# A change to a kernel

A Trainium2 kernel in raw Bass for eight cores. Each change is traced through the code before it is run; then its result is given, and at the end why.

## The inputs

From the reference program:

~~~python
kernel_name = 'mk_seq_postln_d1_jaxref_1024_870cd1'
~~~

The reference program's inputs, by name, type and shape, before any split over the cores:

~~~text
L0_attn_x: float32 [16, 4096, 1024]
L0_attn_Wq: float32 [1024, 1024]
L0_attn_bq: float32 [1024]
L0_attn_Wk: float32 [1024, 1024]
L0_attn_bk: float32 [1024]
L0_attn_Wv: float32 [1024, 1024]
L0_attn_bv: float32 [1024]
L0_attn_Wo: float32 [1024, 1024]
L0_attn_bo: float32 [1024]
L0_ffn_W: float32 [1024, 1024]
L0_ffn_b: float32 [1024]
L0_ffn_V_r: float32 [1024, 32]
L0_ffn_C: float32 [1024, 32]
~~~

## The kernel

This version passes the check below. Parts that the changes do not touch are left out, as marked.

~~~python
import numpy as np
from contextlib import ExitStack
import concourse.bass as bass
import concourse.mybir as mybir
from concourse.bass_utils import run_bass_kernel_spmd
F32 = mybir.dt.float32
BF16 = mybir.dt.bfloat16
AF = mybir.ActivationFunctionType
ALU = mybir.AluOpType
D = 1024
NCH = 8
H = 16
W = 128
WPS = 32
STW = 4
EPS = 1e-5
NEG = -1.0e30
NP = 3
NT = 4
NM = 8
NR = 5
def build_program(n_windows=64):
    assert n_windows % STW == 0
    NW = n_windows
    NST = NW // STW
    TOK = NW * W
    nc = bass.Bass("TRN2", target_bir_lowering=False)
    x_h = nc.dram_tensor("x", [TOK, D], F32, kind="ExternalInput").ap()
    xt_h = nc.dram_tensor("xt", [NST, 128, NCH, STW * W], F32, kind="ExternalInput").ap()
    wq_h = nc.dram_tensor("Wq", [D, D], F32, kind="ExternalInput").ap()
    wk_h = nc.dram_tensor("Wk", [D, D], F32, kind="ExternalInput").ap()
    wv_h = nc.dram_tensor("Wv", [D, D], F32, kind="ExternalInput").ap()
    wo_h = nc.dram_tensor("Wo", [D, D], F32, kind="ExternalInput").ap()
    wft_h = nc.dram_tensor("WfT", [D, D], F32, kind="ExternalInput").ap()
    bq_h = nc.dram_tensor("bq", [128, NCH], F32, kind="ExternalInput").ap()
    bk_h = nc.dram_tensor("bk", [128, NCH], F32, kind="ExternalInput").ap()
    bv_h = nc.dram_tensor("bv", [128, NCH], F32, kind="ExternalInput").ap()
    bo_h = nc.dram_tensor("bo", [D], F32, kind="ExternalInput").ap()
    bf_h = nc.dram_tensor("bf", [D], F32, kind="ExternalInput").ap()
    vrt_h = nc.dram_tensor("VrT", [32, D], F32, kind="ExternalInput").ap()
    ct_h = nc.dram_tensor("CT", [32, D], F32, kind="ExternalInput").ap()
    out_h = nc.dram_tensor("out", [TOK, D], F32, kind="ExternalOutput").ap()
    ctx = ExitStack()
    def S(*a):
        return ctx.enter_context(nc.sbuf_tensor(*a))
    def P(*a):
        return ctx.enter_context(nc.psum_tensor(*a))
    def sem(name):
        return ctx.enter_context(nc.semaphore(name))
# ... lines 50 to 53 left out
    wt = S("wt", [128, NCH, D], BF16)
# ... lines 55 to 61 left out
    xT = S("xT", [128, 2, NCH, STW * W], BF16)
    qT = S("qT", [128, 2, NCH, STW * W], BF16)
    kT = S("kT", [128, NCH, 2 * STW * W], BF16)
    v_sb = S("v_sb", [128, 2 * STW, D], BF16)
    ms = S("ms", [128, NM, 2 * W], F32)
    pr = S("pr", [128, NP, D], BF16)
    pT = S("pT", [128, NT, NCH, W], BF16)
    ao = S("ao", [128, D], BF16)
    aoT = S("aoT", [128, NCH, W], BF16)
    bo_bc = S("bo_bc", [128, D], F32)
    x2b = S("x2b", [128, D], BF16)
    x2T = S("x2T", [128, NCH, W], BF16)
    res = S("res", [128, NR, D], F32)
    mneg = S("mneg", [128, 2, H], F32)
    sums = S("sums", [128, 2, H], F32)
    rec = S("rec", [128, 2, H], F32)
    bst = S("bst", [128, 2, 2, 2, 6], F32)
    mv = S("mv", [128, 2, 2, 2], F32)
    negm = S("negm", [128, 2, 2, 1], F32)
    lnv = S("lnv", [128, 2, 2, 1], F32)
    rstd = S("rstd", [128, 2, 2, 1], F32)
    nmr = S("nmr", [128, 2, 2, 1], F32)
    raw = [w[:].rearrange("p c f -> p (c f)").bitcast(F32)[:, i * D:(i + 1) * D]
           for w in (wt, wo) for i in range(4)]
    ct = xT[0:32, 0, 4:6, :].rearrange("p c f -> p (c f)")
    vrt = xT[0:32, 0, 6:8, :].rearrange("p c f -> p (c f)")
    bvx = x2T
    wf_st = [v_sb[:, i:i + 2, :].rearrange("p a f -> p (a f)").bitcast(F32) for i in (4, 6)]
    wf_st += [res[:, 3, :], res[:, 4, :]]
    dn = [P(f"dn{i}", [128, 512], F32) for i in range(4)]
    sh = [P(f"sh{i}", [128, 512], F32) for i in range(4)]
    all8 = dn + sh
    s_const = sem("s_const")
    s_zero = sem("s_zero")
    s_bias = sem("s_bias")
    s_raw = [sem(f"s_raw{i}") for i in range(8)]
    s_ca = sem("s_ca")
    s_cd = sem("s_cd")
    s_cp = sem("s_cp")
    s_p = sem("s_p")
    s_pa = sem("s_pa")
    s_pd = sem("s_pd")
    s_cv = sem("s_cv")
    s_bf = sem("s_bf")
    s_bo = sem("s_bo")
# ... lines 107 to 109 left out
    s_dense = sem("s_dense")
# ... lines 111 to 123 left out
    s_x2t = sem("s_x2t")
    s_x2 = sem("s_x2")
    s_y1p = sem("s_y1p")
    s_y2p = sem("s_y2p")
    s_out = sem("s_out")
    s_res = [sem(f"s_res{i}") for i in range(NR)]
    s_st = [sem(f"s_st{i}") for i in range(NR)]
    def first(w):
        return w % WPS == 0
    chunks = []
# ... lines 134 to 137 left out
    place = {c: i for i, c in enumerate(chunks)}
    def home(i):
        return i % 8 if i < 28 else i % 4
    def landed(i):
        return 16 * (i // 8 + 1 if i < 28 else 4 + (i - 28) // 4 + 1)
    def cast_from(i):
        kind, c = chunks[i]
        if kind in "xy":
            return xt_h["xy".index(kind), :, 2 * c:2 * c + 2, :].rearrange("p c f -> p (c f)")
        return {"q": wq_h, "k": wk_h, "v": wv_h, "o": wo_h}[kind][c * 128:(c + 1) * 128, :]
    def cast_to(i):
        kind, c = chunks[i]
        if kind in "xy":
            return xT[:, "xy".index(kind), 2 * c:2 * c + 2, :].rearrange("p c f -> p (c f)")
        return {"q": wq, "k": wk, "v": wv, "o": wo}[kind][:, c, :]
    def wait_cast(e, i):
        if i >= 28:
            e.wait_ge(s_cp, i - 27)
        else:
            e.wait_ge(s_cd if i % 2 == 0 else s_ca, i // 2 + 1)
    def quad_banks(j):
        return sh[0:2] if j in (0, 3) else sh[2:4]
    number, evicted_by, nth = {}, {}, {}
    by_number = []
    def count(g, engine):
        number[g] = len(by_number)
        by_number.append(g)
        evicted_by[g] = engine
        nth[g] = 1 + sum(1 for o in by_number[:-1] if evicted_by[o] is engine)
    def qkv_group(st, i):
        if i < 16:
            return ("QK"[i % 2], st, i // 2)
        return ("V", st, (i - 16) // 2, (i - 16) % 2)
    def qkv_groups(s, a, b):
        st = s // STW + 1
        if st >= NST:
            return []
        return [qkv_group(st, 6 * (s % STW) + i) for i in range(a, b)]
    def fold_chunks(s, place):
        return {(1, 3): [0], (1, 4): [1], (1, 5): [2], (1, 6): [3],
                (2, 1): [4], (2, 2): [5], (2, 3): [6], (2, 4): [7]}.get((s, place), [])
    def wo_first(s):
        return s >= NW - STW
    def count_qkv(g):
        count(g, "DVE" if g[0] == "K" or (g[0] == "V" and g[3] == 1) else "ACT")
    def count_fold(s, place):
        for c in fold_chunks(s, place):
            count(("E", c, 0), "DVE")
            count(("E", c, 1), "DVE")
    for s in range(NW + 2):
        for g in qkv_groups(s, 0, 2):
# ... lines 189 to 193 left out
        for g in qkv_groups(s, 3, 4):
            count_qkv(g)
        count_fold(s, 3)
        for g in qkv_groups(s, 4, 6):
            count_qkv(g)
        count_fold(s, 4)
        if s >= 2 and not wo_first(s):
            count(("WF", s - 2, 0), "DVE")
            count(("WF", s - 2, 1), "DVE")
        count_fold(s, 5)
        if s == 1:
            count(("B", 0), "DVE")
            count(("B", 1), "DVE")
        if 1 <= s <= NW:
            count(("WO", s - 1, 0), "DVE")
            count(("WO", s - 1, 1), "DVE")
        if s >= 2 and wo_first(s):
            count(("WF", s - 2, 0), "DVE")
            count(("WF", s - 2, 1), "DVE")
        count_fold(s, 6)
    with ctx:
        block = ctx.enter_context(nc.Block())
        @block.sync
        def _(e):
            def load_chunk(i):
                if i >= 5:
                    e.wait_ge(s_raw[home(i - 5)], landed(i - 5))
                if i >= 28:
                    wait_cast(e, i - 4)
                elif i >= 8:
                    wait_cast(e, i - 8)
                e.dma_start(out=raw[home(i)], in_=cast_from(i)).then_inc(s_raw[home(i)], 16)
            for i in range(36):
                load_chunk(i)
                if i == 9:
                    for src, dst in [(bq_h, bqc), (bk_h, bkc), (bv_h, bvc)]:
                        e.dma_start(out=dst[:], in_=src[:, :]).then_inc(s_bias, 16)
            e.dma_start(out=res[:, 0, :], in_=x_h[0:W, :]).then_inc(s_res[0], 16)
            e.dma_start(out=bo_bc[:], in_=bo_h.rearrange("(o f) -> o f", o=1).broadcast_to([128, D])
                        ).then_inc(s_bo, 16)
            def load_wf(c):
                if c >= 4:
                    e.wait_ge(s_dd, nth["E", c - 4, 1])
                e.dma_start(out=wf_st[c % 4], in_=wft_h[c * 128:(c + 1) * 128, :]).then_inc(s_wf[c % 4], 16)
            def transpose_p(n):
                e.wait_ge(s_e, 4 * (n + 1))
                if n >= NT:
                    e.wait_ge(s_av, (n - NT) // 2 + 1)
                e.dma_start_transpose(pT[:, n % NT], pr[:, n % NP, :]).then_inc(s_pt[n % NT], 16)
            def transpose_x2(w):
                e.wait_ge(s_x2b, w + 1)
                if w >= 1:
                    e.wait_ge(s_dense, number["WF", w - 1, 1] + 1)
                e.dma_start_transpose(x2T[:], x2b[:]).then_inc(s_x2t, 16)
            for s in range(NW + 3):
                if s >= 3:
                    w = s - 3
                    e.wait_ge(s_out, w + 1)
                    e.dma_start(out=out_h[w * W:(w + 1) * W, :], in_=res[:, w % NR, :]
                                ).then_inc(s_st[w % NR], 16)
                if 2 <= s <= NW + 1 and not wo_first(s - 1):
                    transpose_x2(s - 2)
                if s == 2:
                    load_wf(6)
                    load_wf(7)
                if s < NW:
                    transpose_p(4 * s)
                if s == 0:
                    load_chunk(36)
                    load_chunk(37)
                if 1 <= s <= NW:
                    w = s - 1
                    e.wait_ge(s_ao, 2 * w + 2)
                    if w >= 1:
                        e.wait_ge(s_dense, number["WO", w - 1, 1] + 1)
                    e.dma_start_transpose(aoT[:], ao[:]).then_inc(s_aot, 16)
                if s < NW:
                    transpose_p(4 * s + 1)
                if s == 0:
                    load_chunk(38)
                    load_chunk(39)
                if s + 1 < NW:
                    w = s + 1
                    if w >= NR:
                        e.wait_ge(s_st[w % NR], 16 * (w // NR))
                    elif w >= 3:
                        e.wait_ge(s_dd, nth["E", w + 3, 1])
                    e.dma_start(out=res[:, w % NR, :], in_=x_h[w * W:(w + 1) * W, :]
                                ).then_inc(s_res[w % NR], 16)
                if s < NW:
                    transpose_p(4 * s + 2)
                if s == 1:
                    load_wf(4)
                if s < NW:
                    transpose_p(4 * s + 3)
                if s == 0:
                    for c in range(4):
                        load_wf(c)
                if s == 1:
                    load_wf(5)
                if 1 <= s <= NW and wo_first(s):
                    transpose_x2(s - 1)
            for i in range(NR):
                e.wait_ge(s_st[i], 16 * ((NW - 1 - i) // NR + 1))
        @block.tensor
        def _(e):
            def free_bank(g):
                n = number[g]
                if n >= 4:
                    o = by_number[n - 4]
                    e.wait_ge(s_da if evicted_by[o] == "ACT" else s_dd, nth[o])
                return dn[n % 4]
            def project_q(st, co):
                bank = free_bank(("Q", st, co))
                for ci in range(NCH):
                    t = e.matmul(bank[:], wq[:, ci, co * 128:(co + 1) * 128], xT[:, st % 2, ci, :],
                                 start=(ci == 0), stop=(ci == NCH - 1))
                t.then_inc(s_dense, 1)
            def project_k(st, co):
                bank = free_bank(("K", st, co))
                for ci in range(NCH):
                    t = e.matmul(bank[:], wk[:, ci, co * 128:(co + 1) * 128], xT[:, st % 2, ci, :],
                                 start=(ci == 0), stop=(ci == NCH - 1))
                t.then_inc(s_dense, 1)
            def project_v(st, tc, half):
                bank = free_bank(("V", st, tc, half))
                for ci in range(NCH):
                    t = e.matmul(bank[:], xT[:, st % 2, ci, tc * W:(tc + 1) * W],
                                 wv[:, ci, half * 512:(half + 1) * 512],
                                 start=(ci == 0), stop=(ci == NCH - 1))
                t.then_inc(s_dense, 1)
            def project(s, a, b):
                for g in qkv_groups(s, a, b):
                    if s % STW == 0 and a == 0 and g[0] == "Q":
                        if g[1] == 1:
                            wait_cast(e, place["y", 3])
                        else:
                            e.wait_ge(s_xt[g[1] % 2], 64 * ((g[1] - 2) // 2 + 1))
                    if g[0] == "Q":
                        project_q(g[1], g[2])
                    elif g[0] == "K":
                        project_k(g[1], g[2])
                    else:
                        project_v(g[1], g[2], g[3])
            def fold(s, place):
                for c in fold_chunks(s, place):
                    if c == 0:
                        e.wait_ge(s_cv, 32)
                    for half in range(2):
                        bank = free_bank(("E", c, half))
                        e.matmul(bank[:], vrt[:, c * 128:(c + 1) * 128],
                                 ct[:, half * 512:(half + 1) * 512], start=True, stop=True
                                 ).then_inc(s_dense, 1)
            def scores(w, j):
                sc = quad_banks(j)
                if w % STW == 0 and w > 0 and j == 0:
                    e.wait_ge(s_da, nth["Q", w // STW, NCH - 1])
                    e.wait_ge(s_dd, nth["K", w // STW, NCH - 1])
                if w == 0 and j == 0:
                    e.wait_ge(s_pa, 12)
                    e.wait_ge(s_pd, 12)
                if j == 0 and w > 0:
                    e.wait_ge(s_t, H * w)
                elif j == 2:
                    e.wait_ge(s_t, H * w + 8)
                elif j == 3 and w > 0:
                    e.wait_ge(s_ao, 2 * w)
                elif j == 3:
                    e.wait_ge(s_t, 4)
                for hp in range(2):
                    co = 2 * j + hp
                    at = 256 * hp
                    cur = (w % 8) * W
                    for r in range(2):
                        rows = slice(64 * r, 64 * r + 64)
                        q_sl = qT[rows, (w // STW) % 2, co, (w % STW) * W:(w % STW + 1) * W]
                        if first(w):
                            e.matmul(sc[r][:, at + W:at + 2 * W], q_sl, kT[rows, co, cur:cur + W],
                                     start=True, stop=True).then_inc(s_s, 1)
                        elif w % 8 == 0:
                            e.matmul(sc[r][:, at:at + W], q_sl, kT[rows, co, 7 * W:8 * W],
                                     start=True, stop=True)
                            e.matmul(sc[r][:, at + W:at + 2 * W], q_sl, kT[rows, co, cur:cur + W],
                                     start=True, stop=True).then_inc(s_s, 1)
                        else:
                            e.matmul(sc[r][:, at:at + 2 * W], q_sl, kT[rows, co, cur - W:cur + W],
                                     start=True, stop=True).then_inc(s_s, 1)
            def attend(w):
                e.wait_ge(s_t, H * (w + 1) + 4 if w + 1 < NW else H * NW)
                if w % STW == 0 and w > 0:
                    e.wait_ge(s_da, nth["V", w // STW, 3, 0])
                    e.wait_ge(s_dd, nth["V", w // STW, 3, 1])
                for b in range(2):
                    for j in range(2 * b, 2 * b + 2):
# ... lines 388 to 400 left out
            def ffn(w):
                if w == 0:
                    e.wait_ge(s_dd, nth["E", 7, 1])
                e.wait_ge(s_x2t, 16 * (w + 1))
                for half in range(2):
                    bank = free_bank(("WF", w, half))
                    for ci in range(NCH):
                        t = e.matmul(bank[:], x2T[:, ci, :], wt[:, ci, half * 512:(half + 1) * 512],
                                     start=(ci == 0), stop=(ci == NCH - 1))
                    t.then_inc(s_dense, 1)
            def out_proj(w):
                e.wait_ge(s_aot, 16 * (w + 1))
                for half in range(2):
                    bank = free_bank(("WO", w, half))
                    for ci in range(NCH):
                        t = e.matmul(bank[:], aoT[:, ci, :], wo[:, ci, half * 512:(half + 1) * 512],
                                     start=(ci == 0), stop=(ci == NCH - 1))
                    t.then_inc(s_dense, 1)
            for m in range(3):
                for ci in range(NCH):
                    if m == 0 and ci % 2 == 0:
                        wait_cast(e, place["x", ci // 2])
                    wait_cast(e, place["qkv"[m], ci])
                    for b in range(8):
                        if m > 0 and ci == 0:
                            e.wait_ge(s_pa if b % 2 == 0 else s_pd, 4 * (m - 1) + b // 2 + 1)
                        if m < 2:
                            t = e.matmul(all8[b][:], (wq, wk)[m][:, ci, b * 128:(b + 1) * 128],
# ... lines 429 to 434 left out
                        if ci == NCH - 1:
                            t.then_inc(s_p, 1)
            for s in range(NW + 2):
                if s < NW:
# ... lines 439 to 447 left out
                fold(s, 3)
                if s < NW:
                    scores(s, 2)
                    scores(s, 3)
                project(s, 4, 6)
                fold(s, 4)
                if s >= 2 and not wo_first(s):
                    ffn(s - 2)
                fold(s, 5)
                if s == 1:
                    e.wait_ge(s_bvx, 1)
                    wait_cast(e, place["o", 7])
                    for half in range(2):
                        bank = free_bank(("B", half))
                        for ci in range(NCH):
                            t = e.matmul(bank[:], bvx[:, ci, :], wo[:, ci, half * 512:(half + 1) * 512],
                                         start=(ci == 0), stop=(ci == NCH - 1))
                        t.then_inc(s_dense, 1)
                if 1 <= s <= NW:
                    out_proj(s - 1)
                if s >= 2 and wo_first(s):
                    ffn(s - 2)
                fold(s, 6)
        @block.scalar
        def _(e):
            def evict_q(st, co):
                g = ("Q", st, co)
                e.wait_ge(s_dense, number[g] + 1)
                e.activation(qT[:, st % 2, co, :], dn[number[g] % 4][:], AF.Identity,
                             bias=bqc[:, co:co + 1], scale=1.0).then_inc(s_da, 1)
            def evict_v(st, tc):
                g = ("V", st, tc, 0)
                e.wait_ge(s_dense, number[g] + 1)
                e.copy(v_sb[:, (st * STW + tc) % 8, 0:512], dn[number[g] % 4][:]).then_inc(s_da, 1)
            def evict_first(m):
                for b in range(0, 8, 2):
                    e.wait_ge(s_p, 8 * m + b + 1)
                    if m == 0:
                        if b == 0:
                            e.wait_ge(s_bias, 48)
                        e.activation(qT[:, 0, b, :], all8[b][:], AF.Identity, bias=bqc[:, b:b + 1],
                                     scale=1.0).then_inc(s_pa, 1)
                    elif m == 1:
                        e.activation(kT[:, b, 0:STW * W], all8[b][:], AF.Identity,
                                     bias=bkc[:, b:b + 1], scale=1.0).then_inc(s_pa, 1)
                    else:
                        e.copy(v_sb[:, b // 2, 0:512], all8[b][:]).then_inc(s_pa, 1)
            def evict(s, a, b):
                for g in qkv_groups(s, a, b):
                    if g[0] == "Q":
                        evict_q(g[1], g[2])
                    elif g[0] == "V" and g[3] == 0:
                        evict_v(g[1], g[2])
            def exps(w, j):
                n = 4 * w + j
                lo = W if first(w) else 0
                if n >= NP:
                    m = n - NP
                    e.wait_ge(s_pt[m % NT], 16 * (m // NT + 1))
                if j == 0 and w >= 2:
                    e.wait_ge(s_rec, w - 1)
                for hh in range(4):
                    h = 4 * j + hh
                    i = H * w + h
                    e.wait_ge(s_t, i + 1)
                    e.activation(pr[:, n % NP, 256 * hh + lo:256 * hh + 256], ms[:, i % NM, lo:2 * W],
                                 AF.Exp, bias=mneg[:, w % 2, h:h + 1], scale=-1.0,
                                 accum_out=sums[:, w % 2, h:h + 1]).then_inc(s_e, 1)
            def norm_factors(k, w, s_read, read):
                p = w % 2
                if w >= 2:
                    e.wait_ge(s_read, read)
                e.wait_ge(s_bn[k], 4 * w + 3)
                e.activation(lnv[:, k, p, :], mv[:, k, p, 1:2], AF.Ln, bias=eps_c[:], scale=1.0
                             ).then_inc(s_rs[k], 1)
                e.wait_ge(s_rs[k], 3 * w + 1)
                e.activation(rstd[:, k, p, :], lnv[:, k, p, :], AF.Exp, scale=-0.5).then_inc(s_rs[k], 1)
                e.wait_ge(s_rs[k], 3 * w + 2)
                e.wait_ge(s_bn[k], 4 * w + 4)
                e.activation(nmr[:, k, p, :], negm[:, k, p, :], AF.Identity, scale=rstd[:, k, p, :]
                             ).then_inc(s_rs[k], 1)
            def first_norm(w):
                norm_factors(0, w, s_x2, w - 1)
                if w >= 1:
                    e.wait_ge(s_x2t, 16 * w)
                e.wait_ge(s_rs[0], 3 * w + 3)
                e.activation(x2b[:], res[:, w % NR, :], AF.Identity, bias=nmr[:, 0, w % 2, :],
                             scale=rstd[:, 0, w % 2, :]).then_inc(s_x2b, 1)
            for i in range(1, 28, 2):
                e.wait_ge(s_raw[home(i)], landed(i))
                e.copy(cast_to(i), raw[home(i)]).then_inc(s_ca, 1)
                if chunks[i] == ("k", 1):
                    evict_first(0)
                if chunks[i] == ("v", 1):
                    evict_first(1)
            evict_first(2)
            e.wait_ge(s_const, 2)
            e.wait_ge(s_zero, 1)
            for s in range(NW + 2):
                if 2 <= s <= NW + 1 and not wo_first(s - 1):
                    first_norm(s - 2)
                if s < NW:
                    exps(s, 0)
                evict(s, 0, 2)
                if s < NW:
                    exps(s, 1)
                evict(s, 2, 4)
                if s < NW:
                    exps(s, 2)
                evict(s, 4, 6)
                if s < NW:
                    exps(s, 3)
                if 1 <= s <= NW and wo_first(s):
                    first_norm(s - 1)
                if s >= 2:
                    norm_factors(1, s - 2, s_out, s - 3)
        @block.vector
        def _(e):
            def evict_k(st, co):
                g = ("K", st, co)
                at = (st % 2) * STW * W
                e.wait_ge(s_dense, number[g] + 1)
                e.tensor_scalar(out=kT[:, co, at:at + STW * W], in0=dn[number[g] % 4][:],
                                scalar1=bkc[:, co:co + 1], scalar2=None, op0=ALU.add
                                ).then_inc(s_dd, 1)
            def evict_v(st, tc):
                g = ("V", st, tc, 1)
                e.wait_ge(s_dense, number[g] + 1)
                e.tensor_copy(out=v_sb[:, (st * STW + tc) % 8, 512:1024], in_=dn[number[g] % 4][:]
                              ).then_inc(s_dd, 1)
            def evict(s, a, b):
                for g in qkv_groups(s, a, b):
                    if g[0] == "K":
                        evict_k(g[1], g[2])
                    elif g[0] == "V" and g[3] == 1:
                        evict_v(g[1], g[2])
            def evict_first(m):
                for b in range(1, 8, 2):
                    e.wait_ge(s_p, 8 * m + b + 1)
                    if m == 0:
                        if b == 1:
                            e.wait_ge(s_bias, 48)
                        e.tensor_scalar(out=qT[:, 0, b, :], in0=all8[b][:], scalar1=bqc[:, b:b + 1],
                                        scalar2=None, op0=ALU.add).then_inc(s_pd, 1)
                    elif m == 1:
                        e.tensor_scalar(out=kT[:, b, 0:STW * W], in0=all8[b][:],
                                        scalar1=bkc[:, b:b + 1], scalar2=None, op0=ALU.add
                                        ).then_inc(s_pd, 1)
                    else:
                        e.tensor_copy(out=v_sb[:, b // 2, 512:1024], in_=all8[b][:]).then_inc(s_pd, 1)
            def fold(s, place):
                for c in fold_chunks(s, place):
                    if c == 0:
                        e.wait_ge(s_cp, 12)
                    e.wait_ge(s_wf[c % 4], 16 * (c // 4 + 1))
                    for half in range(2):
                        g = ("E", c, half)
                        hs = slice(half * 512, (half + 1) * 512)
                        e.wait_ge(s_dense, number[g] + 1)
                        e.tensor_tensor(out=wt[:, c, hs], in0=dn[number[g] % 4][:],
                                        in1=wf_st[c % 4][:, hs], op=ALU.add).then_inc(s_dd, 1)
            def mask_max(w, j):
                n = 4 * w + j
                lo = W if first(w) else 0
                e.wait_ge(s_s, 4 * n + 4)
                for hh in range(4):
                    h = 4 * j + hh
                    i = H * w + h
                    if i >= NM:
                        e.wait_ge(s_e, i - NM + 1)
                    at = 256 * (hh // 2)
                    e.tensor_tensor_reduce(
                        out=ms[:, i % NM, lo:2 * W], in0=quad_banks(j)[hh % 2][:, at + lo:at + 2 * W],
                        in1=mask[:, lo:2 * W], scale=-0.125, scalar=3.0e38, op0=ALU.add, op1=ALU.min,
                        accum_out=mneg[:, w % 2, h:h + 1]).then_inc(s_t, 1)
            def normalise(w):
# ... lines 624 to 628 left out
                for b in range(2):
                    e.wait_ge(s_av, 2 * w + b + 1)
                    e.tensor_tensor(
# ... lines 632 to 634 left out
                        op=ALU.mult).then_inc(s_ao, 1)
            def add_and_stats(k, w, kind, s_pre):
                p = w % 2
                y = res[:, w % NR, :]
                e.wait_ge(s_pre, w + 1)
                for half in range(2):
                    g = (kind, w, half)
                    hs = slice(half * 512, (half + 1) * 512)
                    e.wait_ge(s_dense, number[g] + 1)
                    e.scalar_tensor_tensor(out=y[:, hs], in0=dn[number[g] % 4][:], scalar=1.0,
                                           in1=y[:, hs], op0=ALU.mult, op1=ALU.add).then_inc(s_dd, 1)
                for half in range(2):
                    e.wait_ge(s_dd, nth[kind, w, half])
                    e.bn_stats(bst[:, k, p, half, :], y[:, half * 512:(half + 1) * 512]
                               ).then_inc(s_bn[k], 1)
                e.wait_ge(s_bn[k], 4 * w + 2)
                if w >= 2:
                    e.wait_ge(s_rs[k], 3 * (w - 2) + 3)
                e.bn_aggr(mv[:, k, p, :], bst[:, k, p, :, :]).then_inc(s_bn[k], 1)
                e.wait_ge(s_bn[k], 4 * w + 3)
                e.tensor_scalar(out=negm[:, k, p, :], in0=mv[:, k, p, 0:1], scalar1=-1.0, scalar2=None,
                                op0=ALU.mult).then_inc(s_bn[k], 1)
            for i in range(0, 28, 2):
                e.wait_ge(s_raw[home(i)], landed(i))
                e.tensor_copy(out=cast_to(i), in_=raw[home(i)]).then_inc(s_cd, 1)
                if chunks[i] == ("q", 6):
                    e.memset(pr[:], 0.0).then_inc(s_zero, 1)
                    e.wait_ge(s_bias, 48)
                    e.tensor_copy(out=bvx[:], in_=bvc[:].unsqueeze(2).broadcast_to([128, NCH, W])
                                  ).then_inc(s_bvx, 1)
                if chunks[i] == ("k", 0):
                    evict_first(0)
                if chunks[i] == ("v", 0):
                    evict_first(1)
            evict_first(2)
            e.wait_ge(s_const, 3)
            for s in range(NW + 2):
                if s < NW:
                    mask_max(s, 0)
                    mask_max(s, 1)
                evict(s, 0, 2)
# ... lines 676 to 680 left out
                fold(s, 3)
                if s < NW:
                    mask_max(s, 2)
                    mask_max(s, 3)
                evict(s, 4, 6)
                fold(s, 4)
                if s >= 2 and not wo_first(s):
                    add_and_stats(1, s - 2, "WF", s_y2p)
                fold(s, 5)
                if s == 1:
                    e.wait_ge(s_bo, 16)
                    for half in range(2):
                        g = ("B", half)
                        hs = slice(half * 512, (half + 1) * 512)
                        e.wait_ge(s_dense, number[g] + 1)
                        e.tensor_tensor(out=bcomb_bc[:, hs], in0=dn[number[g] % 4][:],
                                        in1=bo_bc[:, hs], op=ALU.add).then_inc(s_dd, 1)
                if 1 <= s <= NW:
                    add_and_stats(0, s - 1, "WO", s_y1p)
                if s >= 2 and wo_first(s):
                    add_and_stats(1, s - 2, "WF", s_y2p)
                fold(s, 6)
        @block.gpsimd
        def _(e):
            e.memset(mask[:], 0.0).then_inc(s_const, 1)
            e.memset(eps_c[:], EPS).then_inc(s_const, 1)
            e.wait_ge(s_const, 2)
            e.affine_select(out=mask[:, W:2 * W], in_=mask[:, W:2 * W], compare_op=ALU.is_ge, fill=NEG,
                            base=0, pattern=[[-1, 128]], channel_multiplier=1).then_inc(s_const, 1)
            for i in range(28, 40):
                if chunks[i] == ("o", 0):
                    wait_cast(e, place["v", 2])
                    wait_cast(e, place["v", 3])
                e.wait_ge(s_raw[home(i)], landed(i))
                e.tensor_copy(out=cast_to(i), in_=raw[home(i)]).then_inc(s_cp, 1)
            e.wait_ge(s_p, 24)
            e.dma_start(out=ct, in_=ct_h[:, :]).then_inc(s_cv, 16)
            e.dma_start(out=vrt, in_=vrt_h[:, :]).then_inc(s_cv, 16)
            e.dma_start(out=bffn_bc[:], in_=bf_h.rearrange("(o f) -> o f", o=1).broadcast_to([128, D])
                        ).then_inc(s_bf, 16)
            def load_x(st, i):
                e.dma_start(out=xT[:, st % 2, 2 * i:2 * i + 2, :], in_=xt_h[st, :, 2 * i:2 * i + 2, :]
                            ).then_inc(s_xt[st % 2], 16)
            def second_input(w):
                y = res[:, w % NR, :]
                e.wait_ge(s_x2b, w + 1)
                e.tensor_scalar(out=y, in0=y, scalar1=rstd[:, 0, w % 2, :], scalar2=nmr[:, 0, w % 2, :],
                                op0=ALU.mult, op1=ALU.add).then_inc(s_x2, 1)
                e.wait_ge(s_x2, w + 1)
                e.tensor_tensor(out=y, in0=y, in1=bffn_bc[:], op=ALU.add).then_inc(s_y2p, 1)
            for s in range(NW + 2):
                st = s // STW + 2
                if st < NST:
                    if s % STW == 0 and s > 0:
                        e.wait_ge(s_dense, number["V", st - 2, 3, 1] + 1)
                    if s == 3:
                        e.wait_ge(s_dense, number["E", 7, 1] + 1)
                        load_x(st, 2)
                    if s != 2:
                        load_x(st, s % STW)
                if s == 2:
                    e.wait_ge(s_bf, 16)
                if 2 <= s <= NW + 1 and not wo_first(s - 1):
                    second_input(s - 2)
                if s < NW:
                    y = res[:, s % NR, :]
                    if s == 1:
                        e.wait_ge(s_dd, nth["B", 1])
                        e.wait_ge(s_res[0], 16)
                        e.tensor_tensor(out=res[:, 0, :], in0=res[:, 0, :], in1=bcomb_bc[:], op=ALU.add
                                        ).then_inc(s_y1p, 1)
                    if s >= 1:
                        e.wait_ge(s_res[s % NR], 16 * (s // NR + 1))
                        e.tensor_tensor(out=y, in0=y, in1=bcomb_bc[:], op=ALU.add).then_inc(s_y1p, 1)
                if 1 <= s <= NW and wo_first(s):
                    second_input(s - 1)
                if 2 <= s <= NW + 1:
                    w = s - 2
                    y = res[:, w % NR, :]
                    e.wait_ge(s_rs[1], 3 * w + 3)
                    e.tensor_scalar(out=y, in0=y, scalar1=rstd[:, 1, w % 2, :], scalar2=nmr[:, 1, w % 2, :],
                                    op0=ALU.mult, op1=ALU.add).then_inc(s_out, 1)
    mybir.codegen_inst_isa_subclasses(nc)
    return nc
def kernel(L0_attn_x, L0_attn_Wq, L0_attn_bq, L0_attn_Wk, L0_attn_bk,
           L0_attn_Wv, L0_attn_bv, L0_attn_Wo, L0_attn_bo,
           L0_ffn_W, L0_ffn_b, L0_ffn_V_r, L0_ffn_C):
    x = np.ascontiguousarray(np.asarray(L0_attn_x, dtype=np.float32))
    B, SL, DM = x.shape
# ... lines 770 to 773 left out
    def columns(b):
        return np.ascontiguousarray(np.asarray(b, np.float32).reshape(NCH, 128).T)
# ... lines 776 to 796 left out
    res = run_bass_kernel_spmd(nc, in_maps, core_ids=list(range(n_cores)))
# ... lines 798 to 801 left out
~~~

## The check

Each version is built for the chip and then run in the instruction-level simulator with its race detector on. The run must end, and the outputs must be finite and agree with the reference within bounds. A version can fail by a data race, a semaphore race, a deadlock, NaN or inf, wrong values, a read of memory that it has not written, or a refusal by the build. The simulator fills memory that was never written with NaN and refuses most reads of bytes that still belong to an earlier tile.

## Change 1, to the kernel above

~~~diff
--- before.py
+++ after.py
@@ -69,6 +69,7 @@
     ao = S("ao", [128, D], BF16)
     aoT = S("aoT", [128, NCH, W], BF16)
     bo_bc = S("bo_bc", [128, D], F32)
+    vrt = S("vrt", [32, D], BF16)
     x2b = S("x2b", [128, D], BF16)
     x2T = S("x2T", [128, NCH, W], BF16)
     res = S("res", [128, NR, D], F32)
@@ -83,9 +84,9 @@
     nmr = S("nmr", [128, 2, 2, 1], F32)
     raw = [w[:].rearrange("p c f -> p (c f)").bitcast(F32)[:, i * D:(i + 1) * D]
            for w in (wt, wo) for i in range(4)]
-    ct = xT[0:32, 0, 4:6, :].rearrange("p c f -> p (c f)")
-    vrt = xT[0:32, 0, 6:8, :].rearrange("p c f -> p (c f)")
+    ct = x2b[0:32, :]
     bvx = x2T
+    x2T_tail = xT[:, 0, 0:2, :].rearrange("p c f -> p (c f)").rearrange("p (c f) -> p c f", f=W)
     wf_st = [v_sb[:, i:i + 2, :].rearrange("p a f -> p (a f)").bitcast(F32) for i in (4, 6)]
     wf_st += [res[:, 3, :], res[:, 4, :]]
     dn = [P(f"dn{i}", [128, 512], F32) for i in range(4)]
@@ -151,10 +152,12 @@
             return xT[:, "xy".index(kind), 2 * c:2 * c + 2, :].rearrange("p c f -> p (c f)")
         return {"q": wq, "k": wk, "v": wv, "o": wo}[kind][:, c, :]
     def wait_cast(e, i):
-        if i >= 28:
-            e.wait_ge(s_cp, i - 27)
+        if i >= 32:
+            e.wait_ge(s_cp, i - 31)
         else:
             e.wait_ge(s_cd if i % 2 == 0 else s_ca, i // 2 + 1)
+    def x2T_of(w):
+        return x2T_tail if w >= TAIL - 2 and w % 2 == 1 else x2T
     def quad_banks(j):
         return sh[0:2] if j in (0, 3) else sh[2:4]
     number, evicted_by, nth = {}, {}, {}
@@ -174,10 +177,15 @@
             return []
         return [qkv_group(st, 6 * (s % STW) + i) for i in range(a, b)]
     def fold_chunks(s, place):
-        return {(1, 3): [0], (1, 4): [1], (1, 5): [2], (1, 6): [3],
-                (2, 1): [4], (2, 2): [5], (2, 3): [6], (2, 4): [7]}.get((s, place), [])
-    def wo_first(s):
-        return s >= NW - STW
+        return {(1, 5): [0], (1, 6): [1], (2, 1): [2, 3], (2, 2): [4], (2, 3): [5, 6],
+                (2, 4): [7]}.get((s, place), [])
+    TAIL = NW - STW
+    def ffn_of(s):
+        if s < TAIL:
+            return [s - 2] if s >= 2 else []
+        if s == TAIL:
+            return []
+        return [s - 3] if s <= NW else [s - 3, s - 2]
     def count_qkv(g):
         count(g, "DVE" if g[0] == "K" or (g[0] == "V" and g[3] == 1) else "ACT")
     def count_fold(s, place):
@@ -197,9 +205,9 @@
         for g in qkv_groups(s, 4, 6):
             count_qkv(g)
         count_fold(s, 4)
-        if s >= 2 and not wo_first(s):
-            count(("WF", s - 2, 0), "DVE")
-            count(("WF", s - 2, 1), "DVE")
+        for w in ffn_of(s):
+            count(("WF", w, 0), "DVE")
+            count(("WF", w, 1), "DVE")
         count_fold(s, 5)
         if s == 1:
             count(("B", 0), "DVE")
@@ -207,30 +215,24 @@
         if 1 <= s <= NW:
             count(("WO", s - 1, 0), "DVE")
             count(("WO", s - 1, 1), "DVE")
-        if s >= 2 and wo_first(s):
-            count(("WF", s - 2, 0), "DVE")
-            count(("WF", s - 2, 1), "DVE")
         count_fold(s, 6)
     with ctx:
         block = ctx.enter_context(nc.Block())
         @block.sync
         def _(e):
             def load_chunk(i):
-                if i >= 5:
-                    e.wait_ge(s_raw[home(i - 5)], landed(i - 5))
+                if i >= 3:
+                    e.wait_ge(s_raw[home(i - 3)], landed(i - 3))
                 if i >= 28:
                     wait_cast(e, i - 4)
                 elif i >= 8:
                     wait_cast(e, i - 8)
                 e.dma_start(out=raw[home(i)], in_=cast_from(i)).then_inc(s_raw[home(i)], 16)
-            for i in range(36):
+            for i in range(34):
                 load_chunk(i)
                 if i == 9:
                     for src, dst in [(bq_h, bqc), (bk_h, bkc), (bv_h, bvc)]:
                         e.dma_start(out=dst[:], in_=src[:, :]).then_inc(s_bias, 16)
-            e.dma_start(out=res[:, 0, :], in_=x_h[0:W, :]).then_inc(s_res[0], 16)
-            e.dma_start(out=bo_bc[:], in_=bo_h.rearrange("(o f) -> o f", o=1).broadcast_to([128, D])
-                        ).then_inc(s_bo, 16)
             def load_wf(c):
                 if c >= 4:
                     e.wait_ge(s_dd, nth["E", c - 4, 1])
@@ -242,25 +244,29 @@
                 e.dma_start_transpose(pT[:, n % NT], pr[:, n % NP, :]).then_inc(s_pt[n % NT], 16)
             def transpose_x2(w):
                 e.wait_ge(s_x2b, w + 1)
-                if w >= 1:
+                if w >= TAIL - 1:
+                    e.wait_ge(s_dense, number["WF", w - 2, 1] + 1)
+                elif w >= 1:
                     e.wait_ge(s_dense, number["WF", w - 1, 1] + 1)
-                e.dma_start_transpose(x2T[:], x2b[:]).then_inc(s_x2t, 16)
+                e.dma_start_transpose(x2T_of(w)[:, :, :], x2b[:]).then_inc(s_x2t, 16)
             for s in range(NW + 3):
-                if s >= 3:
-                    w = s - 3
+                for w in ffn_of(s - 1):
                     e.wait_ge(s_out, w + 1)
                     e.dma_start(out=out_h[w * W:(w + 1) * W, :], in_=res[:, w % NR, :]
                                 ).then_inc(s_st[w % NR], 16)
-                if 2 <= s <= NW + 1 and not wo_first(s - 1):
+                if 2 <= s <= NW + 1:
                     transpose_x2(s - 2)
+                if s == 2:
+                    load_wf(5)
+                if s < NW:
+                    transpose_p(4 * s)
                 if s == 2:
                     load_wf(6)
                     load_wf(7)
-                if s < NW:
-                    transpose_p(4 * s)
                 if s == 0:
+                    load_chunk(34)
+                    load_chunk(35)
                     load_chunk(36)
-                    load_chunk(37)
                 if 1 <= s <= NW:
                     w = s - 1
                     e.wait_ge(s_ao, 2 * w + 2)
@@ -270,8 +276,12 @@
                 if s < NW:
                     transpose_p(4 * s + 1)
                 if s == 0:
+                    load_chunk(37)
                     load_chunk(38)
                     load_chunk(39)
+                    e.dma_start(out=res[:, 0, :], in_=x_h[0:W, :]).then_inc(s_res[0], 16)
+                    e.dma_start(out=bo_bc[:], in_=bo_h.rearrange("(o f) -> o f", o=1).broadcast_to(
+                        [128, D])).then_inc(s_bo, 16)
                 if s + 1 < NW:
                     w = s + 1
                     if w >= NR:
@@ -282,17 +292,15 @@
                                 ).then_inc(s_res[w % NR], 16)
                 if s < NW:
                     transpose_p(4 * s + 2)
-                if s == 1:
-                    load_wf(4)
                 if s < NW:
                     transpose_p(4 * s + 3)
                 if s == 0:
-                    for c in range(4):
-                        load_wf(c)
+                    load_wf(0)
+                    load_wf(1)
                 if s == 1:
-                    load_wf(5)
-                if 1 <= s <= NW and wo_first(s):
-                    transpose_x2(s - 1)
+                    load_wf(2)
+                    load_wf(3)
+                    load_wf(4)
             for i in range(NR):
                 e.wait_ge(s_st[i], 16 * ((NW - 1 - i) // NR + 1))
         @block.tensor
@@ -405,7 +413,7 @@
                 for half in range(2):
                     bank = free_bank(("WF", w, half))
                     for ci in range(NCH):
-                        t = e.matmul(bank[:], x2T[:, ci, :], wt[:, ci, half * 512:(half + 1) * 512],
+                        t = e.matmul(bank[:], x2T_of(w)[:, ci, :], wt[:, ci, half * 512:(half + 1) * 512],
                                      start=(ci == 0), stop=(ci == NCH - 1))
                     t.then_inc(s_dense, 1)
             def out_proj(w):
@@ -451,8 +459,8 @@
                     scores(s, 3)
                 project(s, 4, 6)
                 fold(s, 4)
-                if s >= 2 and not wo_first(s):
-                    ffn(s - 2)
+                for w in ffn_of(s):
+                    ffn(w)
                 fold(s, 5)
                 if s == 1:
                     e.wait_ge(s_bvx, 1)
@@ -465,8 +473,6 @@
                         t.then_inc(s_dense, 1)
                 if 1 <= s <= NW:
                     out_proj(s - 1)
-                if s >= 2 and wo_first(s):
-                    ffn(s - 2)
                 fold(s, 6)
         @block.scalar
         def _(e):
@@ -533,18 +539,19 @@
                 e.wait_ge(s_rs[0], 3 * w + 3)
                 e.activation(x2b[:], res[:, w % NR, :], AF.Identity, bias=nmr[:, 0, w % 2, :],
                              scale=rstd[:, 0, w % 2, :]).then_inc(s_x2b, 1)
-            for i in range(1, 28, 2):
+            for i in range(1, 32, 2):
+                if i == 29:
+                    evict_first(2)
                 e.wait_ge(s_raw[home(i)], landed(i))
                 e.copy(cast_to(i), raw[home(i)]).then_inc(s_ca, 1)
                 if chunks[i] == ("k", 1):
                     evict_first(0)
                 if chunks[i] == ("v", 1):
                     evict_first(1)
-            evict_first(2)
             e.wait_ge(s_const, 2)
             e.wait_ge(s_zero, 1)
             for s in range(NW + 2):
-                if 2 <= s <= NW + 1 and not wo_first(s - 1):
+                if 2 <= s <= NW + 1:
                     first_norm(s - 2)
                 if s < NW:
                     exps(s, 0)
@@ -557,10 +564,8 @@
                 evict(s, 4, 6)
                 if s < NW:
                     exps(s, 3)
-                if 1 <= s <= NW and wo_first(s):
-                    first_norm(s - 1)
-                if s >= 2:
-                    norm_factors(1, s - 2, s_out, s - 3)
+                for w in ffn_of(s):
+                    norm_factors(1, w, s_out, w - 1)
         @block.vector
         def _(e):
             def evict_k(st, co):
@@ -598,7 +603,7 @@
             def fold(s, place):
                 for c in fold_chunks(s, place):
                     if c == 0:
-                        e.wait_ge(s_cp, 12)
+                        e.wait_ge(s_cp, 8)
                     e.wait_ge(s_wf[c % 4], 16 * (c // 4 + 1))
                     for half in range(2):
                         g = ("E", c, half)
@@ -654,7 +659,9 @@
                 e.wait_ge(s_bn[k], 4 * w + 3)
                 e.tensor_scalar(out=negm[:, k, p, :], in0=mv[:, k, p, 0:1], scalar1=-1.0, scalar2=None,
                                 op0=ALU.mult).then_inc(s_bn[k], 1)
-            for i in range(0, 28, 2):
+            for i in range(0, 32, 2):
+                if i == 28:
+                    evict_first(2)
                 e.wait_ge(s_raw[home(i)], landed(i))
                 e.tensor_copy(out=cast_to(i), in_=raw[home(i)]).then_inc(s_cd, 1)
                 if chunks[i] == ("q", 6):
@@ -666,7 +673,6 @@
                     evict_first(0)
                 if chunks[i] == ("v", 0):
                     evict_first(1)
-            evict_first(2)
             e.wait_ge(s_const, 3)
             for s in range(NW + 2):
                 if s < NW:
@@ -684,8 +690,8 @@
                     mask_max(s, 3)
                 evict(s, 4, 6)
                 fold(s, 4)
-                if s >= 2 and not wo_first(s):
-                    add_and_stats(1, s - 2, "WF", s_y2p)
+                for w in ffn_of(s):
+                    add_and_stats(1, w, "WF", s_y2p)
                 fold(s, 5)
                 if s == 1:
                     e.wait_ge(s_bo, 16)
@@ -697,8 +703,6 @@
                                         in1=bo_bc[:, hs], op=ALU.add).then_inc(s_dd, 1)
                 if 1 <= s <= NW:
                     add_and_stats(0, s - 1, "WO", s_y1p)
-                if s >= 2 and wo_first(s):
-                    add_and_stats(1, s - 2, "WF", s_y2p)
                 fold(s, 6)
         @block.gpsimd
         def _(e):
@@ -707,15 +711,13 @@
             e.wait_ge(s_const, 2)
             e.affine_select(out=mask[:, W:2 * W], in_=mask[:, W:2 * W], compare_op=ALU.is_ge, fill=NEG,
                             base=0, pattern=[[-1, 128]], channel_multiplier=1).then_inc(s_const, 1)
-            for i in range(28, 40):
-                if chunks[i] == ("o", 0):
-                    wait_cast(e, place["v", 2])
-                    wait_cast(e, place["v", 3])
+            e.dma_start(out=ct, in_=ct_h[:, :]).then_inc(s_cv, 16)
+            e.dma_start(out=vrt[:], in_=vrt_h[:, :]).then_inc(s_cv, 16)
+            wait_cast(e, place["v", 2])
+            wait_cast(e, place["v", 3])
+            for i in range(32, 40):
                 e.wait_ge(s_raw[home(i)], landed(i))
                 e.tensor_copy(out=cast_to(i), in_=raw[home(i)]).then_inc(s_cp, 1)
-            e.wait_ge(s_p, 24)
-            e.dma_start(out=ct, in_=ct_h[:, :]).then_inc(s_cv, 16)
-            e.dma_start(out=vrt, in_=vrt_h[:, :]).then_inc(s_cv, 16)
             e.dma_start(out=bffn_bc[:], in_=bf_h.rearrange("(o f) -> o f", o=1).broadcast_to([128, D])
                         ).then_inc(s_bf, 16)
             def load_x(st, i):
@@ -731,16 +733,14 @@
             for s in range(NW + 2):
                 st = s // STW + 2
                 if st < NST:
-                    if s % STW == 0 and s > 0:
+                    if s == 0:
+                        e.wait_ge(s_p, 24)
+                    elif s % STW == 0:
                         e.wait_ge(s_dense, number["V", st - 2, 3, 1] + 1)
-                    if s == 3:
-                        e.wait_ge(s_dense, number["E", 7, 1] + 1)
-                        load_x(st, 2)
-                    if s != 2:
-                        load_x(st, s % STW)
+                    load_x(st, s % STW)
                 if s == 2:
                     e.wait_ge(s_bf, 16)
-                if 2 <= s <= NW + 1 and not wo_first(s - 1):
+                if 2 <= s <= NW + 1:
                     second_input(s - 2)
                 if s < NW:
                     y = res[:, s % NR, :]
@@ -752,10 +752,7 @@
                     if s >= 1:
                         e.wait_ge(s_res[s % NR], 16 * (s // NR + 1))
                         e.tensor_tensor(out=y, in0=y, in1=bcomb_bc[:], op=ALU.add).then_inc(s_y1p, 1)
-                if 1 <= s <= NW and wo_first(s):
-                    second_input(s - 1)
-                if 2 <= s <= NW + 1:
-                    w = s - 2
+                for w in ffn_of(s):
                     y = res[:, w % NR, :]
                     e.wait_ge(s_rs[1], 3 * w + 3)
                     e.tensor_scalar(out=y, in0=y, scalar1=rstd[:, 1, w % 2, :], scalar2=nmr[:, 1, w % 2, :],
~~~

### Trace

1. The hunks in order.
 - New `vrt` [32, 1024] BF16 (2 KiB per partition). `ct` moves from `xT` slot 0 to `x2b[0:32, :]`. `x2T_tail` is a view of `xT[:, 0, 0:2, :]`.
 - `wait_cast`: the boundary moves from 28 to 32, so chunks 28..31 count on `s_cd`/`s_ca`. `x2T_of` picks the tail buffer.
 - `fold_chunks` is rescheduled. `wo_first` becomes `TAIL`/`ffn_of`, and the counts follow.
 - Sync: lookback 3, 34 chunks up front, `res[0]`, `bo_bc` and the `load_wf` calls moved, `transpose_x2` waits changed, stores by `ffn_of`.
 - Tensor: `x2T_of(w)` in `ffn`, new order at the tail.
 - Scalar and vector: casts run to 31, `evict_first(2)` comes before 29 or 28, `first_norm` always for s-2, `norm_factors(1, ...)` by `ffn_of`.
 - Vector: fold waits `s_cp` 8.
 - GpSimd: `ct`/`vrt` DMAs come early, casts are 32..39, `load_x` order and waits are simpler, final output by `ffn_of`.

2. Space and operands. `vrt` adds 2 KiB per partition; the full total cannot be formed with lines 50 to 53 and 55 to 61 left out. The `ct` and `vrt` DMAs cast F32 to BF16 from GpSimd, which the Trainium skill's DMA page allows only on that queue. Both matmul operands start at partition 0 with 32 rows. These are legal.

3. Tail schedule with NW=64, TAIL=60. `ffn_of`: 59→[57], 60→[], 61→[58], 62→[59], 63→[60], 64→[61], 65→[62, 63]. Every window appears once, in order. Does `x2T_tail` hit live `xT`? It is used for w = 59, 61, 63. The last even super-tile, 14, is projected at s=52..55, and `load_x` stops at s=55. The write for w=59 waits `number["WF", 57, 1] + 1`, which PE issues later than those projections. Transposes 60, 61, 62, 63 wait WF 58, 59, 60, 61, which PE runs at s=61..64, each before the transpose at s=62..65 is needed. No cycle there.

4. `res` slots in the tail. The load of w=63 at s=62 waits for the store of 58, issued at the top of s=62 from `ffn_of(61)`. The load of w=62 at s=61 needs 57, stored at s=60. At s=65, `norm_factors(1, 63, s_out, 62)` needs outputs 0..61, and 61 is done at s=64. These close. PE, counting and DVE all use the order WF, fold 5, B, WO, fold 6.

5. Staging for Wf. Chunk 4 reuses `wf_st[0]` = `v_sb` 4:6 and its eviction moves to (2, 2). Can V(1, 0, 0) overwrite it first? At s=2 groups 16 and 17 come after E5 and E6 (four groups); V16 waits for the group four earlier, E5 half 0, evicted by DVE after E4. Closed by `free_bank`. `wf_st[2]`/`[3]` are `res` 3 and 4; their x loads wait `nth["E", 6, 1]` and `nth["E", 7, 1]`. Closed.

6. Counts of the casts. Scalar runs i=1, 3, ..., 31, so `s_ca` ends at 16; vector i=0, ..., 30, so `s_cd` ends at 16; GpSimd gives `s_cp` 8. The fold's 8 implies casts 28..31 too, since load 32 waits cast 28 and so on. The line building `chunks` is left out; `home` and the "o" guard, with the new GpSimd waits before 32, fit y at 28..31 and o at 32..39.

7. Who waits for y? PE reads all of `xT[:, 1, ci, :]` for ci 0..7 in `project_q(1, 0)` at s=0. Its only wait there is `wait_cast(e, place["y", 3])`. Before, GpSimd cast all four y chunks in order, so one `s_cp` value covered them. Now y3=31 gives `s_ca >= 16`, which covers 29 and 31 on the scalar engine. y0=28 and y2=30 are written by the vector engine and count on `s_cd`, which PE does not wait for here.

8. Does another chain cover 28 and 30? The printed score waits at w=0, j=0 are `s_pa` 12 and `s_pd` 12, met by `evict_first(2)`, which runs before casts 28 and 29. Score j=1 has no wait, and `free_bank` for groups 0 and 1 has none. Scalar's cast 31 waits only for its load, which waited `landed(28)` (the DMA) and cast 27. None of these includes DVE casts 28 or 30. PE's order at s=0 is partly left out, but the count begins with `qkv_groups(s, 0, 2)`. A hidden `s_t` wait before the project cannot be excluded, but no printed one comes before it.

9. Next place: `ct` in `x2b`. It is written once by GpSimd's DMA, and PE waits `s_cv` 32 at c=0. Its readers are the E matmuls: c=0 and 1 at s=1, c=2..7 at s=2 (places 1 to 4). Who else writes `x2b`? Scalar `first_norm(0)` at the top of s=2: `e.activation(x2b[:], res[:, w % NR, :], ...)`.

10. What does that write wait for? `norm_factors(0, 0, ...)` skips its w>=2 wait and waits `s_bn[0]` >= 3 and 4, then `s_rs[0]`. The `s_bn[0]` counts come from `add_and_stats(0, 0)` on DVE at s=1, which follows WO 0 in the dense order. The `s_x2t` wait is skipped at w=0. So the write is ready once WO 0 and its statistics are done.

11. Where are the E reads by then? PE's order after WO 0 at s=1 is `fold(1, 6)` (c=1), then s=2: scores, project and `fold(2, 1)` with c=2 and 3, and on to c=7 at (2, 4). Even c=1 comes after WO 0 and is not among the statistics' waits. No semaphore makes scalar wait for E 7. The `e.wait_ge(s_dd, nth["E", 7, 1])` in `ffn(0)` guards `wt`, not `x2b`. Could `exps` hold scalar back? `first_norm(0)` is issued ahead of `exps(2, 0)`, and the last scalar work of s=1, `exps(1, 3)`, needs from PE only work that PE issued before `fold(1, 5)`. So nothing orders the write after the reads, and rows 0..31 of `x2b` would turn into normalised activations while PE still needs Ct columns.

12. The old code kept `ct` in `xT` slot 0, chunks 4:6, and held the load there until `number["E", 7, 1] + 1`. That guard was removed with the move, and no counterpart was added for `x2b`.

13. Weighing. Build legality, tail order and counts hold as far as printed. Two unordered accesses remain: PE's read of y0 and y2 against DVE's casts at s=0, and scalar's write of `x2b` against PE's reads of `ct` at s=2. The second rests wholly on printed lines and has no hidden escape; the first comes earlier. Wrong values could follow from either, but with the race detector on, the forecast is that a data race is reported first.

Verdict before the run: it fails with a data race (chance of passing: 3 in 100).

### Result

The version failed with a data race.

~~~text
RaceCondition: Single-core race (core 0)
READ(xT) without proper synchronization with prior op WRITE(xT) which is DVE instruction #29, but this READ is only synchronized with DVE instructions through #28.
Prior Instruction I-15313 : DVE TensorCopy out=[dt.bfloat16@xT_set+4096:[[8192, 128], [1, 1024]]] in=[dt.float32@wt_set:[[4096, 128], [1, 1024]]]  update:S[s_cd]++1
Current Instruction I-1824 :  PE Matmult out=[dt.float32@dn0_set:[[512, 128], [1, 512]]] in=[dt.bfloat16@xT_set+4096:[[8192, 128], [1, 512]], dt.bfloat16@wq_set:[[8192, 128], [1, 128]]] start_tensor_calc=True stop_tensor_calc=False tile_size=(128, 128) tile_position=(0, 0) 
~~~

## Trying a fix

Step 7: PE's `xT_set+4096` read is y0; DVE #29 is cast 28, while #28 is the last `evict_first(2)`. PE needs `s_cd` for y2 too. Steps 9 to 12: `ct` needs another home, since a first-norm wait would deadlock; `wt` chunk 7 suits, its columns overwritten only by E 7.

~~~diff
--- before.py
+++ after.py
@@ -85,5 +85,5 @@
     raw = [w[:].rearrange("p c f -> p (c f)").bitcast(F32)[:, i * D:(i + 1) * D]
            for w in (wt, wo) for i in range(4)]
-    ct = x2b[0:32, :]
+    ct = wt[0:32, 7, :]
     bvx = x2T
     x2T_tail = xT[:, 0, 0:2, :].rearrange("p c f -> p (c f)").rearrange("p (c f) -> p c f", f=W)
@@ -335,4 +335,5 @@
                     if s % STW == 0 and a == 0 and g[0] == "Q":
                         if g[1] == 1:
+                            wait_cast(e, place["y", 2])
                             wait_cast(e, place["y", 3])
                         else:
@@ -712,5 +713,4 @@
             e.affine_select(out=mask[:, W:2 * W], in_=mask[:, W:2 * W], compare_op=ALU.is_ge, fill=NEG,
                             base=0, pattern=[[-1, 128]], channel_multiplier=1).then_inc(s_const, 1)
-            e.dma_start(out=ct, in_=ct_h[:, :]).then_inc(s_cv, 16)
             e.dma_start(out=vrt[:], in_=vrt_h[:, :]).then_inc(s_cv, 16)
             wait_cast(e, place["v", 2])
@@ -719,4 +719,6 @@
                 e.wait_ge(s_raw[home(i)], landed(i))
                 e.tensor_copy(out=cast_to(i), in_=raw[home(i)]).then_inc(s_cp, 1)
+            e.wait_ge(s_cp, 8)
+            e.dma_start(out=ct, in_=ct_h[:, :]).then_inc(s_cv, 16)
             e.dma_start(out=bffn_bc[:], in_=bf_h.rearrange("(o f) -> o f", o=1).broadcast_to([128, D])
                         ).then_inc(s_bf, 16)
~~~

`s_cd` 16 covers casts 28 and 30. `ct` now lies in the second half of `raw[3]`, so its DMA follows cast 39 through `s_cp` 8. Each half of E 7 is read before its eviction overwrites it, and no later matmul reads those columns. No space is added, and `s_cv` still ends at 32. The main risk is a further fault in the new tail or left-out lines; a pass is likely. Chance of passing: 84 in 100.

The patched version passed the check.

The patched version passed, so nothing else in the new tail or the folds failed this check; it was not run on a chip. By the printed code, the added wait and the `ct` move each remove an unordered access rather than hide it, but no run tested the `ct` move alone. It gives up the early `ct` load, which now follows cast 39. The forecast's "no later matmul reads those columns" is false of `wt`: `ffn` reads chunk 7, by then holding E 7's result.

## Why change 1 failed

The deciding rule, from the code and the message: a count on one engine's semaphore does not cover another engine's writes, unless a chain of waits leads from those writes to that count. Before the change GpSimd cast all four y chunks in order on `s_cp`, so one wait covered them. The Trainium skill's architecture page says engines synchronise only through semaphores, so a chip could read old bytes of `xT` too.

The trace in hindsight. The forecast was right, by the right cause. Step 7 decided it and holds.

Steps 6 and 7 took y at 28 to 31 from left-out lines; the message bears this out for the first y chunk on DVE. Step 8 left a hidden `s_t` wait open; the message settles that no wait covers that cast. Step 11 relied in part on PE's left-out order for places 1 and 2, though the later folds are printed.

The second fault named, `first_norm(0)` writing `x2b` while PE still reads `ct`, was not reached by the failing run. The patched version does not have it, since `ct` no longer lies in `x2b`; no run showed that race by itself.

To carry over. When casts of one buffer are moved from a single engine to two, check each reader that waited for the last piece only: it now needs a wait on each engine's semaphore, unless a chain of waits already orders that engine's writes before the read.
